# Gated decay-attention layer with quantised context stage and feed-forward block

A Trainium2 kernel in raw Bass, and a series of changes to it. Each change is traced through the code, then its result is given.

A Python `Plan` lists steps once, and one program per engine walks that list and emits its own share with explicit semaphore waits. Sixteen groups of two heads each run "gate", "q" and "k" projections; groups 1 to 14 also run a "v" projection this way. Each projection is seven block products on TensorE from high and low halves split by ScalarE and VectorE, with partial results combined in PSUM banks 0, 1, 2 and the buffer `s7`. Scores, attention and output projection of the previous group are placed in slots between those products, taking PSUM banks from rings whose tokens say when a bank is free. Projection weights arrive on the SP queue in two staging slots, and each reuse of a slot or split buffer waits for a counted token raised after its last read.

## The inputs

The reference program's inputs, by name, type and shape:

~~~text
x: float32 [2, 512, 1024]
ctx_4096: float32 [2, 1024, 1024]
L0_attn_qkv_w: float32 [12288, 1024]
L0_attn_out_w: float32 [1024, 4096]
L0_attn_gate_w: float32 [4096, 1024]
L0_attn_norm_w: float32 [4096]
L0_xattn_x1_scale: float32 [1]
L0_xattn_x1_zp: float32 [1]
L0_xattn_x2_scale: float32 [1]
L0_xattn_x2_zp: float32 [1]
L0_ffn_up: float32 [16, 64, 256]
L0_ffn_down: float32 [16, 256, 64]
L0_ffn_perm: int32 [1024]
~~~

## The kernel

This version passes the check below. Parts that the changes do not touch are left out, as marked.

~~~python
import concourse.bass as bass
from concourse import mybir
from contextlib import ExitStack
F32 = mybir.dt.float32
F16 = mybir.dt.float16
BF16 = mybir.dt.bfloat16
I32 = mybir.dt.int32
ALU = mybir.AluOpType
ACT = mybir.ActivationFunctionType
P = 128
B, S, D = 2, 512, 1024
KT = D // P
ST = S // P
H, HD = 32, 128
GH = 2
NG = H // GH
HT = S // 2
CTX = 1024
FH, FD, FM = 16, 64, 256
FP = FH * FD // P
HALF = 512
W_SCALE = 64.0
G_SCALE = 1.0 / 16.0
EPS = 1e-5
Q_MAX = 255.0
Q_MID = 128.0
ROUND = 1.5 * 2.0 ** 23
LAYER_IDX, N_LAYERS = 1, 32
NSTAGE = 5
NH = 8
POOL_SUMS = (0, 2, 4)
QT = KT // 2
BLK = QT * P
PRODUCTS = {1: (0, 0, 0), 2: (1, 1, 0), 3: (6, 3, 1), 4: (3, 6, 2), 5: (2, 2, 1), 6: (4, 4, 1), 7: (5, 5, 2)}
UNITS = (0, 1, 2, 3)
LAST_UNITS = (0, 2, 1, 3)
AHEAD = 2
LAG = 3
BEHIND = 3
STAGGER = (1, 1)
SCORE_GROUPS = ((0,), (1, 3), (2,))
S_OFF = {0: 0, 1: S, 3: 2 * S - P, 2: 2 * S}
N_SCORES = sum(S - P * j for j in range(ST))
SEMAPHORES = (
    ["const_in", "ones_set", "quant_set", "x_hi", "x_lo", "w_hi", "w_lo", "sig", "silu", "qkv_hi", "qkv_lo",
     "gate_sig", "score_mm", "decayed", "s_hi", "s_lo", "attend_mm", "sq", "gated", "g_hi", "g_lo", "ssq", "out_mm",
     "acc", "ctx_scaled", "ctx_clamped", "row_mm", "row", "norm_mm", "norm_var", "norm_eps", "norm_rstd",
     "resid", "stats", "aggr", "var_eps", "rstd", "shift", "normed", "q1_scaled", "q1_clamped", "q1_n", "q1_tmm",
     "q1_t", "rsum_mm", "rsum", "rowed", "x_mm", "x_acc", "t_mm", "t_copy", "ffn_in", "up_mm", "gelu", "down_mm", "y", "sum_act", "sum1", "sq_pool", "sum2", "sq_last", "total_mm", "mean", "mean2", "var", "var_c",
     "inv", "rs", "y_sub", "y_pool", "y_mul", "stored", "bits_set", "x_t1", "x_t3", "x_t2", "x_t4", "pair_sum",
     "prod_mm", "seeded", "p7_copied", "u3", "c22", "v_mm", "v_copied", "v_sub"]
    + ["stashed", "stash_out"] + [f"ctx_in{b}" for b in range(B)] + [f"pair_in{i}" for i in range(2)] + [f"v_turned{r}" for r in range(GH * 2)] + [f"xm_in{i}" for i in range(4)]
    + [f"raw_in{i}" for i in range(NSTAGE)] + [f"raw_out{i}" for i in range(NSTAGE)]
    + [f"decay_in{i}" for i in range(2)]
    + [f"gathered{b}_{p}" for b in range(B) for p in range(FP)]
)
HELD = ("held", 0)
class Ring:
    def __init__(self, slots, free_at):
        self.slots, self.free_at, self.at = list(slots), free_at, 0
    def take(self):
        assert any(self.free_at[slot] is not HELD for slot in self.slots)
        while self.free_at[self.slots[self.at]] is HELD:
            self.at = (self.at + 1) % len(self.slots)
        slot, self.at = self.slots[self.at], (self.at + 1) % len(self.slots)
        token, self.free_at[slot] = self.free_at[slot], HELD
        return slot, slot, token
    def give(self, slot, token):
        self.free_at[slot] = token
    def join(self, other):
        self.slots += other.slots
class Plan:
    def __init__(self):
# ... lines 74 to 81 left out
        self.ffn_w = None
        self.t_mm, self.t_seeded, self.t_p7, self.t_u3, self.t_c22, self.s7_free = {}, None, None, None, None, None
        self.qk_done, self.qk_free = {}, None
        self.gate_done, self.gate_free = {}, [None] * GH
        self.sig_at, self.sig_free = 0, [None, None]
        self.decay_ready, self.decay_free = {}, [None, None]
        self.v_done, self.v_hl_free, self.v_turned = [None, None], [None, None], [None] * GH * 2
        self.s_ready, self.s_free = None, None
        self.g_done, self.g_free = {}, [None, None]
        self.ssq_done, self.acc_done = ("ones_set", 1), {}
        self.ctx_done, self.stash = [None, None], None
        self.row_done, self.row_free = [None, None], None
        self.q1n_free, self.q1t_free = {}, {}
# ... lines 95 to 100 left out
    def tick(self, name, by=1):
        self.value[name] = self.value.get(name, 0) + by
        return name, self.value[name]
    def add(self, kind, **fields):
        fields["kind"] = kind
        self.steps.append(fields)
        return fields
    def load(self, b, s):
        i, slot, free = self.raw.take()
        self.add("load", b=b, s=s, slot=slot, free=free)
        return i, self.tick(f"raw_in{slot}", 16)
    def load_ffn_weights(self, free):
        for name in ("up", "down"):
            self.add("ffn_load", name=name, free=free)
            self.ffn_w = self.tick("ffn_in", 16)
    def stash_scale(self):
        item = self.stash = self.unsplit.pop(0)
        self.add("stash_scale", slot=item["slot"], landed=item["landed"])
        item["scaled"] = self.tick("ctx_scaled")
# ... lines 120 to 126 left out
    def load_ctx(self, b, free):
        for i in range(2):
            self.add("ctx_load", b=b, i=i, free=free[i], stashed=("stash_out", self.value["stash_out"]))
            self.ctx_done[b] = self.tick(f"ctx_in{b}", 16)
    def load_pair(self, what):
        slot = self.loads % 2
        self.loads += 1
        self.add("pair_load", what=what, slot=slot, free=self.pair_slot_free[slot])
        landed = self.tick(f"pair_in{slot}", 16)
        self.unsplit.append(dict(what=what, slot=slot, landed=landed))
    def split_pair(self, part):
        item = self.unsplit[0]
        wp = self.pairs_split % 2
        if part == 0:
            item["ready"] = {}
            item["s1"], item["s2"], item["s4"] = (self.tick("pair_sum") for _ in range(3))
            self.add("pair_sum", slot=item["slot"], landed=item["landed"], free=self.tmp_free, s1=item["s1"],
                     s2=item["s2"])
        ready = (item["landed"], item["s1"], item["s4"])[part]
        self.add("pair_split", part=part, slot=item["slot"], wp=wp, ready=ready, free=self.wp_free[wp],
                 hi=self.tick("w_hi"))
        lo = self.tick("w_lo")
        for block in ((0, 1), (2, 3), (4, 5, 6))[part]:
            item["ready"][block] = lo
        if part == 2:
            self.pair_slot_free[item["slot"]] = self.tmp_free = lo
            self.w_ready[wp] = item["ready"]
            self.pairs_split += 1
            self.unsplit.pop(0)
    def split_vo(self, part):
        item = self.unsplit[0]
        late = item["what"] == ("o", NG - 1)
        self.add("vo_split", part=part, slot=item["slot"], ready=item["landed"], late=late,
                 free=[self.t_mm[6]] if late else [self.vo_free] + self.v_turned[1:], hi=self.tick("w_hi"))
        lo = self.tick("w_lo")
        if late:
            self.late_ready = lo
        else:
            self.vo_ready = [lo] if part == 0 else [self.vo_ready[0], lo]
        if part == 1:
            self.pair_slot_free[item["slot"]] = lo
            self.unsplit.pop(0)
    def product(self, i):
        wp = self.pairs % 2
        block, x, bank = PRODUCTS[i]
        free = {1: self.bank_free[0], 7: self.bank_free[2], 2: self.t_seeded, 6: self.t_seeded, 5: self.t_u3,
                4: self.t_u3, 3: self.t_c22}[i]
        xb = None if x in self.x_block_met else self.x_block[x]
        self.x_block_met.add(x)
        self.add("product", i=i, wp=wp, free=free, w=self.w_ready[wp][block], x=xb)
        mm = self.t_mm[i] = self.tick("prod_mm")
        if i == 3:
            self.wp_free[wp] = mm
            self.pairs += 1
        return mm
    def seed(self):
        self.add("seed", mm=self.t_mm[1], free=self.bank_free[1])
        self.t_seeded = self.tick("seeded")
    def copy_p7(self):
        self.add("copy_p7", mm=self.t_mm[7], free=self.s7_free)
        self.t_p7 = self.tick("p7_copied")
    def add_u3(self):
        self.add("u3", mm=self.t_mm[6], p7=self.t_p7)
        self.t_u3 = self.tick("u3")
    def add_c22(self):
        self.add("c22", mm=self.t_mm[5])
        self.t_c22 = self.tick("c22")
    def result(self, r):
        place, sign = ((0, 1.0), (1, 1.0), (2, -1.0), (None, -1.0))[r]
        return self.t_c22 if r == 3 else self.t_mm[(2, 3, 4)[r]], place, sign
    def release(self, place, token):
        if place is None:
            self.s7_free = token
        else:
            self.bank_free[place] = token
    def gate_out(self, r):
        done, place, sign = self.result(r)
        self.add("gate_out", r=r, done=done, place=place, sign=sign, free=self.gate_free[r // 2])
        self.gate_done[r // 2] = self.tick("gate_sig")
        self.release(place, self.gate_done[r // 2])
    def silu(self, done, place, sign, dst, dst_free):
        gi = self.sig_at % 2
        self.sig_at += 1
        st = self.add("silu", done=done, place=place, sign=sign, gi=gi, sig_free=self.sig_free[gi], sig=self.tick("sig"),
                      silu=self.tick("silu"), dst=dst, free=dst_free, hi=self.tick("qkv_hi"))
        self.sig_free[gi] = st["silu"]
        return self.tick("qkv_lo")
    def qk_out(self, which, r):
        done, place, sign = self.result(r)
        lo = self.silu(done, place, sign, (which, r), self.qk_free)
        self.release(place, lo)
        self.qk_done[(which, r // 2)] = lo
    def v_out(self, r):
        done, place, sign = self.result(r)
        lo = self.silu(done, place, sign, ("v_unit", r), self.s_free if r == 0 else self.vo_free)
        self.release(place, lo)
        self.add("v_turn", r=r, ready=lo, free=max(self.v_hl_free))
        self.v_turned[r] = self.tick(f"v_turned{r}", 16)
        if r == 0:
            self.s_free = self.v_turned[r]
        if r == 1:
            self.v_done = [[self.v_turned[2:], self.v_turned[:2]] for _ in range(B)]
    def begin_v(self, b):
        (_, bank0, free0), (_, bank1, free1) = self.main_ring.take(), self.main_ring.take()
        return dict(b=b, banks=(bank0, bank1), free=(free0, free1), mm=[None, None])
    def part_v(self, v, part):
        b, half, x = v["b"], part % 2, (0, 2, 1, 3)[part]
        met = x in self.x_block_met
        self.x_block_met.add(x)
        before = (v["free"][0], v["free"][1], v.get("copied"), v.get("sub"))[part]
        mm = self.tick("v_mm")
        self.add("v_part", part=part, b=b, bank=v["banks"][half], block=x, before=before, w=self.vo_ready[part // 2],
                 x=None if met else self.x_block[x])
        if part == 0:
            v["gi"] = self.sig_at % 2
            self.sig_at += 1
            self.add("v_copy", bank=v["banks"][0], mm=mm, gi=v["gi"], free=self.sig_free[v["gi"]])
            v["copied"] = self.tick("v_copied")
        elif part == 1:
            self.add("v_sub", bank=v["banks"][1], mm=mm, gi=v["gi"], copied=v["copied"])
            v["sub"] = self.sig_free[v["gi"]] = self.tick("v_sub")
        else:
            v["mm"][half] = self.vo_free = mm
    def end_v(self, v, half):
        bank = v["banks"][half]
        done = self.silu(v["mm"][half], bank, 1.0, ("v", v["b"], half), self.v_hl_free[v["b"]])
        self.v_done[v["b"]] = [[done]] * GH
        self.main_ring.give(bank, done)
    def values(self, b):
        v = self.begin_v(b)
        self.part_v(v, 0)
        self.part_v(v, 1)
        self.part_v(v, 2)
        self.end_v(v, 0)
        self.part_v(v, 3)
        self.end_v(v, 1)
    def scores(self, n, unit):
        h, b = n * GH + unit // 2, unit % 2
        st = self.add("scores", h=h, b=b, qk=max(self.qk_done[("q", unit // 2)], self.qk_done[("k", unit // 2)]),
                      s_free=self.s_free, decay=self.decay_ready[h % 2], parts=[])
        for _ in SCORE_GROUPS:
            i, bank, free = self.main_ring.take()
            part = dict(bank=bank, free=free, mm=self.tick("score_mm"), decayed=self.tick("decayed"),
                        hi=self.tick("s_hi"))
            self.s_ready = self.tick("s_lo")
            self.main_ring.give(bank, self.s_ready)
            st["parts"].append(part)
        self.qk_free = part["mm"]
        self.decay_free[h % 2] = part["decayed"]
    def attend(self, n, unit):
        h, b = n * GH + unit // 2, unit % 2
        i, bank, free = self.aring.take()
        gi = self.sig_at % 2
        self.sig_at += 1
        st = self.add("attend", h=h, b=b, bank=bank, free=free, s=self.s_ready, v=self.v_done[b][h % GH], gi=gi,
                      mm=self.tick("attend_mm"), sq_free=self.sig_free[gi], sq=self.tick("sq"),
                      gate=self.gate_done[h % GH], gated=self.tick("gated"), g_free=self.g_free[b],
                      hi=self.tick("g_hi"), ssq_before=self.ssq_done)
        self.s_free = st["mm"]
        self.v_hl_free[b] = st["mm"]
        self.gate_free[h % GH] = st["gated"]
        self.g_done[(h % GH, b)] = self.tick("g_lo")
        self.aring.give(bank, self.g_done[(h % GH, b)])
        self.ssq_done = self.sig_free[gi] = self.tick("ssq")
    def out(self, n, b, s, half):
        i, bank, free = self.main_ring.take()
        st = self.add("out", n=n, b=b, s=s, half=half, bank=bank, free=free, w=self.vo_ready[1] if n < NG - 1 else self.late_ready,
                      gated=max(self.g_done[(i, b)] for i in range(GH)), mm=self.tick("out_mm"),
                      before=self.acc_done.get((b, s, half)))
        self.acc_done[(b, s, half)] = self.tick("acc")
        self.main_ring.give(bank, self.acc_done[(b, s, half)])
        self.g_free[b] = st["mm"]
        if n < NG - 1:
            self.vo_free = st["mm"]
    def load_decay(self, h):
        slot = h % 2
        self.add("decay", h=h, free=self.decay_free[slot])
        self.decay_ready[slot] = self.tick(f"decay_in{slot}", 16)
    def x_split(self, block):
        self.add("x_split", block=block, hi=self.tick("x_hi"))
        self.x_block[block] = self.tick("x_lo")
# ... lines 308 to 315 left out
    def norm(self, s, b, ready):
        self.add("stats", b=b, s=s, ready=ready, stats=self.tick("stats"), aggr=self.tick("aggr"),
                 eps=self.tick("var_eps"), rstd=self.tick("rstd"))
        yield None
        st = self.add("normalise", b=b, s=s, rstd=("rstd", self.steps_rstd(b, s)), shift=self.tick("shift"))
        yield self.tick("normed")
    def steps_rstd(self, b, s):
        return next(st["rstd"][1] for st in reversed(self.steps) if st["kind"] == "stats" and (st["b"], st["s"]) == (b, s))
# ... lines 324 to 481 left out
def main_part(plan):
# ... lines 483 to 492 left out
    def load_next():
        if items:
            plan.load_pair(items.pop())
    def split_pair(part):
        if plan.unsplit and plan.unsplit[0]["what"][0] in ("gate", "q", "k", "vt"):
            plan.split_pair(part)
            if part == 2:
                load_next()
    def split_vo():
        plan.split_vo(0)
        plan.split_vo(1)
        load_next()
    def stash():
        plan.stash_scale()
        plan.stash_round()
        load_next()
    def x_load(block):
        plan.add("x_load", block=block)
        plan.tick(f"xm_in{block}", 16)
    def x_sum(name):
        plan.add(name)
        plan.tick(name)
    plan.tick("const_in", 64)
    plan.tick("ones_set")
    x_load(0)
    load_next()
    x_load(1)
    x_load(3)
    load_next()
    x_load(2)
    plan.load_decay(0)
    plan.load_decay(1)
    plan.add("dummy")
    plan.tick("bits_set")
    vs = [plan.begin_v(b) for b in range(B)]
    plan.x_split(0)
    plan.split_vo(0)
    x_sum("x_t1")
    plan.x_split(2)
    for v in vs:
        plan.part_v(v, 0)
    plan.split_vo(1)
    load_next()
    plan.x_split(1)
    for v in vs:
        plan.part_v(v, 1)
    plan.x_split(3)
    for v in vs:
        plan.part_v(v, 2)
    plan.split_pair(0)
    x_sum("x_t3")
    plan.x_split(5)
    x_sum("x_t2")
    plan.add("x_t4", split=plan.x_block[1])
    plan.tick("x_t4")
    plan.split_pair(1)
    split_pair(2)
    for v in vs:
        plan.part_v(v, 3)
    plan.x_split(4)
    plan.x_split(6)
    def product_pair(kind, n, slots):
        def out(r):
            if kind == "v":
                plan.v_out(r)
            elif kind != "gate":
                plan.qk_out(kind, r)
        def fill(place):
            for f in slots.get(place, ()):
                f()
        fill("start")
        plan.product(1)
        plan.seed()
        fill("p1")
        plan.product(7)
        plan.copy_p7()
        fill("p7")
        plan.product(2)
        out(0)
        fill("p2")
        plan.product(6)
        plan.add_u3()
        fill("p6")
        plan.product(5)
        plan.add_c22()
        out(3)
        fill("p5")
        plan.product(4)
        out(2)
        fill("p4")
        plan.product(3)
        out(1)
        fill("p3")
    for n in range(NG):
        first, last, stashing = n == 0, n == NG - 1, 0 < n <= B * KT // 2
        def score(i):
            return lambda: plan.scores(n - 1, UNITS[i])
        def attend(i):
            return lambda: plan.attend(n - 1, UNITS[i])
        def out(*js):
            return [lambda j=j: plan.out(n - 1, j // 8, j // 2 % 4, j % 2) for j in js]
        def part(i):
            return lambda: split_pair(i)
        def value(b):
            return lambda: plan.values(b)
        def gate(r):
            return lambda: plan.gate_out(r)
        product_pair("gate", n, {
            "p7": [lambda v=v, half=half: plan.end_v(v, half) for half in range(2) for v in vs] + [part(0)],
            "p6": [gate(0)],
            "p5": [part(1)],
            "p4": [part(2), lambda: plan.add("quant_consts")],
            "p3": [gate(1)],
        } if first else {
            "start": [score(0)],
            "p1": [part(0)],
            "p7": [attend(0), score(1)],
            "p2": [part(1)],
            "p6": [attend(1), score(2), gate(0)],
            "p5": [part(2)],
            "p4": [attend(2), score(3)],
            "p3": [gate(1), split_vo],
        })
        gate_rest = [gate(3), gate(2)]
        product_pair("q", n, {"p1": gate_rest, "p7": [part(0)], "p6": [part(1)], "p4": [part(2)]} if first else {
            "p1": [attend(3)] + gate_rest + [value(0)],
            "p7": [part(0)],
            "p6": [part(1)],
            "p4": [part(2)],
            "p3": [value(1)],
        } if last else {
            "p1": [attend(3)] + out(0, 1) + gate_rest,
            "p7": [part(0)],
            "p6": out(2, 3) + [part(1)],
            "p5": out(4, 5),
            "p4": [part(2)],
        })
        if not first:
            plan.load_decay(n * GH)
            plan.load_decay(n * GH + 1)
        product_pair("k", n, {"p2": [part(0)], "p5": [part(1)], "p3": [part(2)]} if first else {
            "p1": [split_vo],
            "p6": out(0, 1),
        } if last else {
            "p1": out(6, 7) + ([stash] if stashing else []),
            "p2": [part(0)],
            "p6": out(8, 9),
            "p5": [part(1)] + out(10, 11),
            "p3": [part(2)],
        })
        if not (first or last):
            product_pair("v", n, {
                "p1": out(12, 13),
                "p2": [part(0)],
                "p6": out(14, 15),
                "p5": [part(1)],
                "p3": [part(2)],
            })
def final_part(plan):
    n = NG - 1
    products_over = plan.t_mm[3]
    for slot in range(NSTAGE):
        plan.raw.free_at[slot] = plan.tmp_free if slot == 4 else plan.pair_slot_free[slot // 2]
    late = plan.unsplit[0]["slot"]
    def out(n, *js):
        for j in js:
            plan.out(n, j // 8, j // 2 % 4, j % 2)
# ... lines 660 to 669 left out
    def some(phase, steps):
        for _ in range(steps):
            next(phase, None)
# ... lines 673 to 718 left out
def make_plan():
    plan = Plan()
    main_part(plan)
    final_part(plan)
    return plan
class Chip:
    def __init__(self, nc, stack, dram):
        def sb(name, shape, dt):
            return stack.enter_context(nc.sbuf_tensor(name, shape, dt))
        self.dram = dram
        self.sem = {n: stack.enter_context(nc.semaphore(n)) for n in SEMAPHORES}
# ... lines 730 to 748 left out
        self.ones16 = sb("ones16", [P, P], BF16)
        self.perm_sb = sb("perm_sb", [P, KT], I32)
        self.quant_sb = sb("quant_sb", [P, 4], F32)
        self.qc = sb("quant_consts", [P, 8], F32)
        self.neg_half = sb("neg_half", [P, ST], F32)
        self.stats = sb("stats", [P, B * ST, 2, 6], F32)
        self.small = sb("small", [P, B * ST, 8], F32)
        self.x2p = [a[:, :, :].rearrange("p t d -> p (t d)").rearrange("p (k s) -> p k s", k=KT) for a in self.acc]
        block = [self.xb[:, i].rearrange("p n k s -> p (n k s)") for i in range(7)]
        self.ctx_block = [[block[2 * b + i].bitcast(BF16) for i in range(2)] for b in range(B)]
        self.ctx_q = [[block[2 * b + k // 4].bitcast(BF16)[:, k % 4 * D:(k % 4 + 1) * D] for k in range(KT)]
                      for b in range(B)]
        ffn = self.wp[:, :, :, :, :].rearrange("p w n c m -> p (w n c m)").bitcast(F32)
# ... lines 762 to 782 left out
        self.banks = [stack.enter_context(nc.psum_tensor(f"bank{i}", [P, HALF], F32)) for i in range(8)]
# ... lines 784 to 800 left out
    def pair_blocks(self, part, slot, wp):
        blocks = (slice(0, 2), slice(2, 4), slice(4, 7))[part]
        src = self.sums_pair[:, :] if part == 2 else self.raw_pair[:, slot, blocks]
        return src.rearrange("p c m -> p (c m)"), [self.wp[:, wp, n, blocks].rearrange("p c m -> p (c m)")
                                                    for n in range(2)]
    def stash_of(self, slot):
        raw = self.raw_pair[:, slot].rearrange("p c m -> p (c m)").rearrange("p (k d) -> p k d", k=2)
        return raw, raw.bitcast(BF16)[:, :, 0:D]
    def vo_part(self, part, slot, late):
        src = self.raw_pair[:, slot, 2 * part:2 * part + 2].rearrange("p c m -> p (c m)")
        dst = self.vo_late if late else self.vo
        return src, [dst[:, n, part * D:(part + 1) * D] for n in range(2)]
    def x_source(self, block):
        first, last = slice(0, QT), slice(QT, KT)
        return {0: (self.x2p[0][:, first, :], 1.0, "xm_in0", 16), 1: (self.x2p[0][:, last, :], 1.0, "xm_in3", 16),
                2: (self.t1_32, 1.0, "x_t1", 1), 3: (self.x2p[1][:, last, :], 1.0, "xm_in2", 16),
                4: (self.t2_32, -1.0, "x_t2", 1), 5: (self.x2p[1][:, first, :], 1.0, "x_t3", 1),
                6: (self.x2p[0][:, last, :], 1.0, "x_t4", 1)}[block]
    def placed(self, place):
        return self.s7[:, :] if place is None else self.banks[place][:, :]
# ... lines 821 to 827 left out
    def gate_at(self, st):
        return self.gates[:, st["h"] % GH, st["b"]]
    def small_of(self, st):
        return self.small[:, st["b"] * ST + st["s"]]
    def stats_of(self, st):
        return self.stats[:, st["b"] * ST + st["s"]]
def like(ap, dst):
    return ap if len(dst.shape) == 2 else ap.rearrange("p (b s) -> p b s", b=B)
def until(engine, sem, token):
    if token is not None:
        engine.wait_ge(sem[token[0]], token[1])
def sync_program(sp, c, plan):
    sem = c.sem
    for st in plan.steps:
        kind = st["kind"]
        if kind == "load":
            until(sp, sem, st["free"])
            sp.dma_start(c.raw[st["slot"]][:, :], c.dram["x_n"][st["b"], st["s"]]).then_inc(sem[f"raw_in{st['slot']}"], 16)
        elif kind == "ffn_load":
            until(sp, sem, st["free"])
# ... lines 848 to 852 left out
        elif kind == "pair_load":
            slot = st["slot"]
            until(sp, sem, st["free"])
            sp.dma_start(c.raw_pair[:, slot].rearrange("p (h c) m -> p h (c m)", h=GH),
                         c.pair_source(st["what"])).then_inc(sem[f"pair_in{slot}"], 16)
        elif kind == "v_turn":
            r = st["r"]
            sp.wait_ge(sem["qkv_lo"], st["ready"][1])
            until(sp, sem, st["free"])
            sp.dma_start(c.v_hl[:, r % 2, :, :, :, 1 - r // 2].rearrange("p n b i d -> p (n b i) d"),
                         c.v_units[r], transpose=True).then_inc(sem[f"v_turned{r}"], 16)
        elif kind == "stash_round":
            sp.wait_ge(sem["stashed"], st["done"][1])
            sp.dma_start(c.dram["ctx16"][st["b"]][:, st["i"] * 2 * D:(st["i"] + 1) * 2 * D].rearrange("p (k d) -> p k d", k=2),
                         c.stash_of(st["slot"])[1]).then_inc(sem["stash_out"], 16)
        elif kind == "ctx_load":
            b, i = st["b"], st["i"]
            until(sp, sem, st["free"])
            sp.wait_ge(sem["stash_out"], st["stashed"][1])
            sp.dma_start(c.ctx_block[b][i], c.dram["ctx16"][b][:, i * 4 * D:(i + 1) * 4 * D]
                         ).then_inc(sem[f"ctx_in{b}"], 16)
        elif kind == "x_load":
            b, half = ((0, 0), (1, 0), (1, 1), (0, 1))[st["block"]]
            ks = slice(half * QT, (half + 1) * QT)
            sp.dma_start(c.x2p[b][:, ks, :], c.dram["x_t"][:, ks, b * S:(b + 1) * S]
                         ).then_inc(sem[f"xm_in{st['block']}"], 16)
def three(pe, out, pairs):
    n = 3 * len(pairs)
    m = 0
    for (a_hi, a_lo), (b_hi, b_lo) in pairs:
        for a, b in ((a_hi, b_hi), (a_hi, b_lo), (a_lo, b_hi)):
            m += 1
            last = pe.matmul(out, a, b, start=m == 1, stop=m == n)
    return last
def tensor_program(pe, c, plan):
    sem = c.sem
    for st in plan.steps:
# ... lines 890 to 909 left out
        elif kind == "v_part":
# ... lines 911 to 916 left out
            for i in range(2):
                cols, out = slice((2 * b + i) * P, (2 * b + i + 1) * P), bank[:, i * GH * HD:(i + 1) * GH * HD]
                plain = first and i == 0
                for k in range(QT):
# ... lines 921 to 924 left out
                    mm = pe.matmul(out, x_lo, w_hi, start=False, stop=k == QT - 1, skip_group_check=True)
            mm.then_inc(sem["v_mm"])
        elif kind == "scores":
            q, k = (c.units[name][:, st["h"] % GH, :, b] for name in ("q", "k"))
# ... lines 929 to 935 left out
                    width += n
                mm.then_inc(sem["score_mm"])
        elif kind == "attend":
            bank = c.banks[st["bank"]]
            until(pe, sem, st["free"])
            pe.wait_ge(sem["s_lo"], st["s"][1])
            for token in st["v"]:
                until(pe, sem, token)
            for j in range(ST):
                at = slice(S_OFF[j], S_OFF[j] + S - P * j)
                vh, vl = (c.v_hl[:, j // 2, n, b, j % 2, st["h"] % GH] for n in range(2))
                sh, sl = c.s_hl[:, 0, at], c.s_hl[:, 1, at]
                pe.matmul(bank[:, j * P:S], vh, sh, start=j == 0, stop=False)
                pe.matmul(bank[:, j * P:S], vh, sl, start=False, stop=False)
# ... lines 950 to 961 left out
        elif kind == "context_row":
            pe.wait_ge(sem["quant_set"], 1)
            pe.wait_ge(sem[f"ctx_in{b}"], st["ready"][1])
            for half, part in enumerate(st["parts"]):
                bank, outs = c.banks[part["bank"]], slice(half * HALF, (half + 1) * HALF)
# ... lines 967 to 1026 left out
        elif kind == "total":
# ... lines 1028 to 1036 left out
            pe.wait_ge(sem["y"], st["y"][1])
            pe.matmul(tot1, c.ones32[:, :], y, start=first and not st["last"], stop=st["last"]).then_inc(sem["total_mm"])
            pe.wait_ge(sem["sq_last"], st["sq"][1])
            pe.matmul(tot2, c.ones32[:, :], sq, start=first and not st["last"], stop=st["last"]).then_inc(sem["total_mm"])
def scalar_program(act, c, plan):
    sem, d = c.sem, c.dram
# ... lines 1043 to 1045 left out
    for st in plan.steps:
        kind = st["kind"]
        b = st.get("b")
        if kind == "pair_split":
            src, (hi, _) = c.pair_blocks(st["part"], st["slot"], st["wp"])
            until(act, sem, st["free"])
            act.wait_ge(sem[st["ready"][0]], st["ready"][1])
            act.activation(hi, src, ACT.Copy, scale=W_SCALE).then_inc(sem["w_hi"])
        elif kind == "vo_split":
            src, (hi, _) = c.vo_part(st["part"], st["slot"], st["late"])
            for token in st["free"]:
                until(act, sem, token)
            act.wait_ge(sem[st["ready"][0]], st["ready"][1])
            act.activation(hi, src, ACT.Copy, scale=W_SCALE).then_inc(sem["w_hi"])
        elif kind == "x_split":
            src, sign, name, value = c.x_source(st["block"])
            src = src.rearrange("p k s -> p (k s)") if len(src.shape) == 3 else src
            act.wait_ge(sem[name], value)
            act.activation(c.xb[:, st["block"], 0].rearrange("p k s -> p (k s)"), src, ACT.Copy,
                           scale=sign).then_inc(sem["x_hi"])
        elif kind == "seed":
            act.wait_ge(sem["prod_mm"], st["mm"][1])
            until(act, sem, st["free"])
            act.activation(c.banks[1][:, :], c.banks[0][:, :], ACT.Copy).then_inc(sem["seeded"])
        elif kind == "copy_p7":
            act.wait_ge(sem["prod_mm"], st["mm"][1])
            until(act, sem, st["free"])
            act.activation(c.s7[:, :], c.banks[2][:, :], ACT.Copy).then_inc(sem["p7_copied"])
        elif kind == "gate_out":
            r = st["r"]
# ... lines 1076 to 1084 left out
        elif kind == "silu":
# ... lines 1086 to 1090 left out
            until(act, sem, st["free"])
            act.activation(dst, like(src, dst), ACT.Copy).then_inc(sem["qkv_hi"])
        elif kind == "scores":
            for group, part in zip(SCORE_GROUPS, st["parts"]):
# ... lines 1095 to 1097 left out
                act.activation(c.s_hl[:, 0, at:at + width], c.banks[part["bank"]][:, 0:width], ACT.Copy,
                               scale=1.0).then_inc(sem["s_hi"])
        elif kind == "attend":
            bank = c.banks[st["bank"]]
            act.wait_ge(sem["attend_mm"], st["mm"][1])
            until(act, sem, st["sq_free"])
            act.activation(c.sig32[st["gi"]][:, :], bank[:, :], ACT.Square).then_inc(sem["sq"])
            act.wait_ge(sem["gated"], st["gated"][1])
            until(act, sem, st["g_free"])
            act.activation(c.g_hl[b][:, st["h"] % GH, 0], bank[:, :], ACT.Copy, scale=G_SCALE).then_inc(sem["g_hi"])
        elif kind == "stash_scale":
            src, _ = c.stash_of(st["slot"])
            act.wait_ge(sem[f"pair_in{st['slot']}"], st["landed"][1])
            act.wait_ge(sem["quant_set"], 1)
            act.activation(src, src, ACT.Relu, bias=c.z2, scale=c.inv2).then_inc(sem["ctx_scaled"])
        elif kind == "normalise":
            x, sm = c.acc[b][:, st["s"], :], c.small_of(st)
            act.wait_ge(sem["shift"], st["shift"][1])
            act.activation(x, x, ACT.Identity, bias=sm[:, 7:8], scale=sm[:, 3:4]).then_inc(sem["normed"])
        elif kind == "quantise":
            act.wait_ge(sem["normed"], st["x"][1])
            act.wait_ge(sem["quant_set"], 1)
            until(act, sem, st["free"])
            act.activation(c.raw[st["slot"]][:, :], c.acc[b][:, st["s"], :], ACT.Identity, bias=c.z1,
                           scale=c.inv1).then_inc(sem["q1_scaled"])
        elif kind == "q1_transpose":
            act.wait_ge(sem["q1_tmm"], st["mm"][1])
            until(act, sem, st["dst_free"])
            act.activation(c.q1_t[b][st["s"] % 2][:, :, :].rearrange("p k s -> p (k s)"),
                           c.banks[st["bank"]][:, :].bitcast(BF16), ACT.Copy).then_inc(sem["q1_t"])
        elif kind == "x2_store":
            raw = c.raw[st["slot"]]
            for half, part in enumerate(st["parts"]):
                act.wait_ge(sem["t_mm"], part["mm"][1])
                until(act, sem, st["free"])
                act.activation(raw[:, half * HALF:(half + 1) * HALF], c.banks[part["bank"]][:, :],
                               ACT.Copy).then_inc(sem["t_copy"])
            act.wait_ge(sem["t_copy"], part["copy"][1])
            cols = slice(st["s"] * P, (st["s"] + 1) * P)
# ... lines 1137 to 1159 left out
def vector_program(dve, c, plan):
# ... lines 1161 to 1165 left out
    def split_low(src, scale, hi, lo):
        return dve.scalar_tensor_tensor(out=lo, in0=src, scalar=scale, in1=hi, op0=ALU.mult, op1=ALU.subtract)
    for st in plan.steps:
        kind = st["kind"]
        b = st.get("b")
        if kind == "pair_split":
            src, (hi, lo) = c.pair_blocks(st["part"], st["slot"], st["wp"])
            dve.wait_ge(sem["w_hi"], st["hi"][1])
            split_low(src, W_SCALE, hi, lo).then_inc(sem["w_lo"])
        elif kind == "vo_split":
            src, (hi, lo) = c.vo_part(st["part"], st["slot"], st["late"])
            dve.wait_ge(sem["w_hi"], st["hi"][1])
            split_low(src, W_SCALE, hi, lo).then_inc(sem["w_lo"])
        elif kind == "x_t1":
            dve.wait_ge(sem["xm_in0"], 16)
            dve.wait_ge(sem["xm_in1"], 16)
            dve.tensor_tensor(c.t1_32.rearrange("p (k s) -> p k s", k=QT), c.x2p[0][:, 0:QT, :], c.x2p[1][:, 0:QT, :],
                              ALU.subtract).then_inc(sem["x_t1"])
        elif kind == "x_t3":
            t3 = c.x2p[1][:, 0:QT, :]
            dve.wait_ge(sem["xm_in2"], 16)
            dve.wait_ge(sem["x_t1"], 1)
            dve.tensor_tensor(t3, c.x2p[1][:, QT:KT, :], t3, ALU.subtract).then_inc(sem["x_t3"])
        elif kind == "x_split":
            src, sign, _, _ = c.x_source(st["block"])
            src = src.rearrange("p k s -> p (k s)") if len(src.shape) == 3 else src
            hi, lo = (c.xb[:, st["block"], n].rearrange("p k s -> p (k s)") for n in range(2))
            dve.wait_ge(sem["x_hi"], st["hi"][1])
            split_low(src, sign, hi, lo).then_inc(sem["x_lo"])
        elif kind == "u3":
            bank = c.banks[2]
            dve.wait_ge(sem["prod_mm"], st["mm"][1])
            dve.wait_ge(sem["p7_copied"], st["p7"][1])
            dve.tensor_tensor(bank[:, :], c.banks[1][:, :], c.s7[:, :], ALU.add).then_inc(sem["u3"])
        elif kind == "c22":
            dve.wait_ge(sem["prod_mm"], st["mm"][1])
            dve.tensor_tensor(c.s7[:, :], c.banks[1][:, :], c.s7[:, :], ALU.add).then_inc(sem["c22"])
        elif kind == "v_sub":
            bank = c.banks[st["bank"]]
            dve.wait_ge(sem["v_copied"], st["copied"][1])
            dve.wait_ge(sem["v_mm"], st["mm"][1])
            dve.tensor_tensor(bank[:, :], c.sig32[st["gi"]][:, :], bank[:, :], ALU.subtract).then_inc(sem["v_sub"])
        elif kind == "silu":
            src, (hi, lo) = c.placed(st["place"]), c.split_target(st["dst"])
# ... lines 1210 to 1341 left out
        elif kind == "last_shift":
            if b == 1:
                y = c.x2p[b][:, st["p"], :]
                dve.wait_ge(sem["mean"], st["mean"][1])
                dve.tensor_tensor(y, y, c.sums[b][0], ALU.subtract).then_inc(sem["y_sub"])
        elif kind == "last_scale":
            y = c.x2p[b][:, st["p"], :]
# ... lines 1349 to 1351 left out
def gpsimd_program(pool, c, plan):
    sem, d = c.sem, c.dram
    for st in plan.steps:
# ... lines 1355 to 1361 left out
            pool.tensor_tensor(s3, a11, a21, ALU.add)
            pool.tensor_tensor(a21, a21, a22, ALU.add).then_inc(sem["pair_sum"])
            pool.wait_ge(sem["pair_sum"], st["s1"][1])
            pool.tensor_tensor(s2, a11, a21, ALU.add).then_inc(sem["pair_sum"])
            pool.wait_ge(sem["pair_sum"], st["s2"][1])
            pool.tensor_tensor(s4, a12, s2, ALU.add).then_inc(sem["pair_sum"])
        elif kind == "x_t2":
            pool.wait_ge(sem["x_t1"], 1)
            pool.wait_ge(sem["xm_in2"], 16)
            pool.tensor_tensor(c.t2_32.rearrange("p (k s) -> p k s", k=QT), c.t1_32.rearrange("p (k s) -> p k s", k=QT),
                               c.x2p[1][:, QT:KT, :], ALU.add).then_inc(sem["x_t2"])
        elif kind == "x_t4":
            t4 = c.x2p[0][:, QT:KT, :]
            pool.wait_ge(sem["x_t2"], 1)
            pool.wait_ge(sem["x_lo"], st["split"][1])
            pool.tensor_tensor(t4, c.t2_32.rearrange("p (k s) -> p k s", k=QT), t4, ALU.subtract).then_inc(sem["x_t4"])
        elif kind == "attend":
            pool.wait_ge(sem["sq"], st["sq"][1])
            pool.wait_ge(sem[st["ssq_before"][0]], st["ssq_before"][1])
            pool.tensor_tensor(c.ssq[:, b], c.ssq[:, b], c.sig32[st["gi"]][:, :], ALU.add).then_inc(sem["ssq"])
        elif kind == "row_scale":
            sm = c.small_of(st)
            pool.wait_ge(sem["norm_var"], st["var"][1])
            pool.tensor_tensor(sm[:, 5:6], sm[:, 4:5], c.neg_half[:, 0:1], ALU.pow).then_inc(sem["norm_rstd"])
        elif kind == "stats":
            sm = c.small_of(st)
            pool.wait_ge(sem["aggr"], st["aggr"][1])
            pool.tensor_scalar(sm[:, 2:3], sm[:, 1:2], EPS, None, ALU.add).then_inc(sem["var_eps"])
            pool.wait_ge(sem["var_eps"], st["eps"][1])
            pool.tensor_tensor(sm[:, 3:4], sm[:, 2:3], c.neg_half[:, 0:1], ALU.pow).then_inc(sem["rstd"])
        elif kind == "gather":
            p = st["p"]
            for token in st["stored"]:
                pool.wait_ge(sem[token[0]], token[1])
            pool.wait_ge(sem["const_in"], 64)
            pool.wait_ge(sem["t_mm"], st["over"][1])
            pool.indirect_dma_start(c.x2p[b][:, p, :], None, d["scratch"][b],
                                    bass.IndirectOffsetOnAxis(ap=c.perm_sb[:, p:p + 1], axis=0)
# ... lines 1400 to 1434 left out
def kernel(x, ctx_4096, L0_attn_qkv_w, L0_attn_out_w, L0_attn_gate_w, L0_attn_norm_w, L0_xattn_x1_scale,
# ... lines 1436 to 1439 left out
    def rows(a):
        return np.ascontiguousarray(a)
# ... lines 1442 to 1466 left out
    dram = {n: nc.dram_tensor(n, a.shape, mybir.dt.from_np(a.dtype), kind="ExternalInput").ap() for n, a in data.items()}
    dram["out"] = [nc.dram_tensor(f"out_t{b}", (D, S), F32, kind="ExternalOutput").ap() for b in range(B)]
    dram["ctx16"] = [nc.dram_tensor(f"ctx16_{b}", (P, KT * D), BF16, kind="Internal").ap() for b in range(B)]
    dram["scratch"] = [nc.dram_tensor(f"x2_t{b}", (D, S), F32, kind="Internal").ap() for b in range(B)]
# ... lines 1471 to 1474 left out
~~~

## The check

Each version is built for the chip and then run in the instruction-level simulator with its race detector on. The run must end, and the outputs must be finite and agree with the reference within bounds. A version can fail by a data race (a PSUM bank conflict among them), a semaphore race, a deadlock, NaN or inf, wrong values, a read of memory that it has not written, or a refusal by the build. The simulator fills memory that was never written with NaN and refuses most reads of bytes that still belong to an earlier tile.

## Change 1, to the kernel above

~~~diff
--- before.py
+++ after.py
@@ -1186,6 +1186,16 @@
             dve.wait_ge(sem["xm_in2"], 16)
             dve.wait_ge(sem["x_t1"], 1)
             dve.tensor_tensor(t3, c.x2p[1][:, QT:KT, :], t3, ALU.subtract).then_inc(sem["x_t3"])
+        elif kind == "x_t2":
+            dve.wait_ge(sem["x_t1"], 1)
+            dve.wait_ge(sem["xm_in2"], 16)
+            dve.tensor_tensor(c.t2_32.rearrange("p (k s) -> p k s", k=QT), c.t1_32.rearrange("p (k s) -> p k s", k=QT),
+                              c.x2p[1][:, QT:KT, :], ALU.add).then_inc(sem["x_t2"])
+        elif kind == "x_t4":
+            t4 = c.x2p[0][:, QT:KT, :]
+            dve.wait_ge(sem["x_t2"], 1)
+            dve.wait_ge(sem["x_lo"], st["split"][1])
+            dve.tensor_tensor(t4, c.t2_32.rearrange("p (k s) -> p k s", k=QT), t4, ALU.subtract).then_inc(sem["x_t4"])
         elif kind == "x_split":
             src, sign, _, _ = c.x_source(st["block"])
             src = src.rearrange("p k s -> p (k s)") if len(src.shape) == 3 else src
@@ -1365,16 +1375,6 @@
             pool.tensor_tensor(s2, a11, a21, ALU.add).then_inc(sem["pair_sum"])
             pool.wait_ge(sem["pair_sum"], st["s2"][1])
             pool.tensor_tensor(s4, a12, s2, ALU.add).then_inc(sem["pair_sum"])
-        elif kind == "x_t2":
-            pool.wait_ge(sem["x_t1"], 1)
-            pool.wait_ge(sem["xm_in2"], 16)
-            pool.tensor_tensor(c.t2_32.rearrange("p (k s) -> p k s", k=QT), c.t1_32.rearrange("p (k s) -> p k s", k=QT),
-                               c.x2p[1][:, QT:KT, :], ALU.add).then_inc(sem["x_t2"])
-        elif kind == "x_t4":
-            t4 = c.x2p[0][:, QT:KT, :]
-            pool.wait_ge(sem["x_t2"], 1)
-            pool.wait_ge(sem["x_lo"], st["split"][1])
-            pool.tensor_tensor(t4, c.t2_32.rearrange("p (k s) -> p k s", k=QT), t4, ALU.subtract).then_inc(sem["x_t4"])
         elif kind == "attend":
             pool.wait_ge(sem["sq"], st["sq"][1])
             pool.wait_ge(sem[st["ssq_before"][0]], st["ssq_before"][1])
~~~

The change moves the `x_t2` and `x_t4` steps from `gpsimd_program` to `vector_program`, with the same operands, waits and semaphore increments. Two things are to be checked: whether each semaphore these steps wait on is raised by work that does not itself wait behind them in the Vector queue, and whether `x_t4` overwrites `x2p[0][:, QT:KT, :]` only after both reads for `x_split` block 1.

In `main_part` the `x_t2` and `x_t4` steps stand after `x_t1`, after `x_split` of blocks 0, 2, 1, 3 and 5, and after `x_t3`. `x_t2` waits for `x_t1` at 1, raised earlier on the same Vector queue, and for `xm_in2` at 16, which `x_t3` has already waited for there. `x_t4` waits for `x_t2`, raised by the step before it, and for `x_lo`, which `x_split` raises on this queue. VectorE is strict FIFO, so each count comes from a finished load or from a step in front. `x_split(4)` and `x_split(6)`, which need the two results, stand later in the plan. No circle can form.

`x_lo` is ticked 1 for block 0, 2 for block 2 and 3 for block 1, so `split=plan.x_block[1]` means `x_lo` at 3. Block 1 has two reads: the ScalarE copy that raises `x_hi`, and `split_low`, which waits for that `x_hi` before it reads and raises `x_lo`. A count of 3 follows both reads. `x_t4` then rewrites `x2p[0][:, QT:KT, :]` element for element.

Verdict: it passes the check.

Result: the version passed the check.

## Change 2, on top of change 1

This one passes the check and is taken as given; a later change starts from it.

~~~diff
--- before.py
+++ after.py
@@ -138,7 +138,7 @@
         item = self.unsplit[0]
         wp = self.pairs_split % 2
         if part == 0:
-            item["ready"] = {}
+            item["ready"] = self.w_ready[wp] = {}
             item["s1"], item["s2"], item["s4"] = (self.tick("pair_sum") for _ in range(3))
             self.add("pair_sum", slot=item["slot"], landed=item["landed"], free=self.tmp_free, s1=item["s1"],
                      s2=item["s2"])
@@ -148,9 +148,8 @@
         lo = self.tick("w_lo")
         for block in ((0, 1), (2, 3), (4, 5, 6))[part]:
             item["ready"][block] = lo
-        if part == 2:
+        if len(item["ready"]) == 7:
             self.pair_slot_free[item["slot"]] = self.tmp_free = lo
-            self.w_ready[wp] = item["ready"]
             self.pairs_split += 1
             self.unsplit.pop(0)
     def split_vo(self, part):
@@ -518,8 +517,8 @@
     load_next()
     x_load(1)
     x_load(3)
+    x_load(2)
     load_next()
-    x_load(2)
     plan.load_decay(0)
     plan.load_decay(1)
     plan.add("dummy")
@@ -528,30 +527,24 @@
     plan.x_split(0)
     plan.split_vo(0)
     x_sum("x_t1")
-    plan.x_split(2)
-    for v in vs:
-        plan.part_v(v, 0)
     plan.split_vo(1)
     load_next()
+    plan.x_split(2)
     plan.x_split(1)
-    for v in vs:
-        plan.part_v(v, 1)
     plan.x_split(3)
-    for v in vs:
-        plan.part_v(v, 2)
+    for part in range(2):
+        for v in vs:
+            plan.part_v(v, part)
     plan.split_pair(0)
     x_sum("x_t3")
     plan.x_split(5)
+    plan.split_pair(2)
+    for v in vs:
+        plan.part_v(v, 2)
     x_sum("x_t2")
     plan.add("x_t4", split=plan.x_block[1])
     plan.tick("x_t4")
-    plan.split_pair(1)
-    split_pair(2)
-    for v in vs:
-        plan.part_v(v, 3)
-    plan.x_split(4)
-    plan.x_split(6)
-    def product_pair(kind, n, slots):
+    def product_pair(kind, n, slots, order=(1, 7, 2, 6, 5, 4, 3)):
         def out(r):
             if kind == "v":
                 plan.v_out(r)
@@ -561,28 +554,22 @@
             for f in slots.get(place, ()):
                 f()
         fill("start")
-        plan.product(1)
-        plan.seed()
-        fill("p1")
-        plan.product(7)
-        plan.copy_p7()
-        fill("p7")
-        plan.product(2)
-        out(0)
-        fill("p2")
-        plan.product(6)
-        plan.add_u3()
-        fill("p6")
-        plan.product(5)
-        plan.add_c22()
-        out(3)
-        fill("p5")
-        plan.product(4)
-        out(2)
-        fill("p4")
-        plan.product(3)
-        out(1)
-        fill("p3")
+        met = set()
+        for i in order:
+            fill(f"to{i}")
+            plan.product(i)
+            met.add(i)
+            if i == 1:
+                plan.seed()
+            elif i == 7:
+                plan.copy_p7()
+            elif i == 5:
+                plan.add_c22()
+            if i in (6, 7) and {6, 7} <= met:
+                plan.add_u3()
+            if i in (2, 5, 4, 3):
+                out({2: 0, 5: 3, 4: 2, 3: 1}[i])
+            fill(f"p{i}")
     for n in range(NG):
         first, last, stashing = n == 0, n == NG - 1, 0 < n <= B * KT // 2
         def score(i):
@@ -597,56 +584,68 @@
             return lambda: plan.values(b)
         def gate(r):
             return lambda: plan.gate_out(r)
+        def end_v(b, half):
+            return lambda: plan.end_v(vs[b], half)
         product_pair("gate", n, {
-            "p7": [lambda v=v, half=half: plan.end_v(v, half) for half in range(2) for v in vs] + [part(0)],
-            "p6": [gate(0)],
-            "p5": [part(1)],
-            "p4": [part(2), lambda: plan.add("quant_consts")],
-            "p3": [gate(1)],
+            "p1": [lambda: plan.x_split(4)],
+            "p2": [part(1), load_next, lambda: plan.x_split(6)],
+            "to6": [lambda: plan.part_v(vs[0], 3)],
+            "p6": [lambda: plan.part_v(vs[1], 3), gate(0), part(0), end_v(0, 0)],
+            "p5": [gate(3), end_v(1, 0), part(1)],
+            "p4": [gate(2), part(2)],
+            "p3": [gate(1), lambda: plan.add("quant_consts")],
         } if first else {
-            "start": [score(0)],
-            "p1": [part(0)],
+            "p1": ([score(0)] if n == 1 else []) + [part(0)],
             "p7": [attend(0), score(1)],
             "p2": [part(1)],
             "p6": [attend(1), score(2), gate(0)],
             "p5": [part(2)],
             "p4": [attend(2), score(3)],
             "p3": [gate(1), split_vo],
-        })
+        }, (1, 2, 7, 6, 5, 4, 3) if first else (1, 7, 2, 6, 5, 4, 3))
         gate_rest = [gate(3), gate(2)]
-        product_pair("q", n, {"p1": gate_rest, "p7": [part(0)], "p6": [part(1)], "p4": [part(2)]} if first else {
+        product_pair("q", n, {
+            "p7": [part(0)],
+            "p6": [part(1)],
+            "p5": [end_v(0, 1)],
+            "p4": [part(2)],
+        } if first else {
             "p1": [attend(3)] + gate_rest + [value(0)],
             "p7": [part(0)],
             "p6": [part(1)],
             "p4": [part(2)],
             "p3": [value(1)],
         } if last else {
-            "p1": [attend(3)] + out(0, 1) + gate_rest,
-            "p7": [part(0)],
-            "p6": out(2, 3) + [part(1)],
+            "p1": [attend(3)] + gate_rest,
+            "p2": [part(0)] + out(0, 1),
+            "p6": [part(1)],
+            "p7": out(2, 3),
             "p5": out(4, 5),
             "p4": [part(2)],
-        })
+        }, (1, 2, 6, 7, 5, 4, 3) if not (first or last) else (1, 7, 2, 6, 5, 4, 3))
         if not first:
             plan.load_decay(n * GH)
             plan.load_decay(n * GH + 1)
-        product_pair("k", n, {"p2": [part(0)], "p5": [part(1)], "p3": [part(2)]} if first else {
+        product_pair("k", n, {
+            "p7": [part(0)],
+            "p6": [end_v(1, 1)],
+            "p5": [part(1), part(2)],
+        } if first else {
             "p1": [split_vo],
             "p6": out(0, 1),
         } if last else {
             "p1": out(6, 7) + ([stash] if stashing else []),
             "p2": [part(0)],
-            "p6": out(8, 9),
-            "p5": [part(1)] + out(10, 11),
-            "p3": [part(2)],
+            "p6": out(8, 9) + [part(1)],
+            "p5": out(10, 11) + [part(2)],
         })
         if not (first or last):
             product_pair("v", n, {
                 "p1": out(12, 13),
                 "p2": [part(0)],
-                "p6": out(14, 15),
-                "p5": [part(1)],
-                "p3": [part(2)],
+                "p6": out(14, 15) + [part(1)],
+                "p5": [part(2)],
+                "p4": [lambda: plan.scores(n, UNITS[0])],
             })
 def final_part(plan):
     n = NG - 1
~~~

## Change 3, to the kernel above

~~~diff
--- before.py
+++ after.py
@@ -48,8 +48,8 @@
      "resid", "stats", "aggr", "var_eps", "rstd", "shift", "normed", "q1_scaled", "q1_clamped", "q1_n", "q1_tmm",
      "q1_t", "rsum_mm", "rsum", "rowed", "x_mm", "x_acc", "t_mm", "t_copy", "ffn_in", "up_mm", "gelu", "down_mm", "y", "sum_act", "sum1", "sq_pool", "sum2", "sq_last", "total_mm", "mean", "mean2", "var", "var_c",
      "inv", "rs", "y_sub", "y_pool", "y_mul", "stored", "bits_set", "x_t1", "x_t3", "x_t2", "x_t4", "pair_sum",
-     "prod_mm", "seeded", "p7_copied", "u3", "c22", "v_mm", "v_copied", "v_sub"]
-    + ["stashed", "stash_out"] + [f"ctx_in{b}" for b in range(B)] + [f"pair_in{i}" for i in range(2)] + [f"v_turned{r}" for r in range(GH * 2)] + [f"xm_in{i}" for i in range(4)]
+     "prod_mm", "seeded", "p7_copied", "u3", "c22", "v_mm", "v_copied", "v_sub", "v_turned"]
+    + ["stashed", "stash_out"] + [f"ctx_in{b}" for b in range(B)] + [f"pair_in{i}" for i in range(2)] + [f"xm_in{i}" for i in range(4)]
     + [f"raw_in{i}" for i in range(NSTAGE)] + [f"raw_out{i}" for i in range(NSTAGE)]
     + [f"decay_in{i}" for i in range(2)]
     + [f"gathered{b}_{p}" for b in range(B) for p in range(FP)]
@@ -85,7 +85,7 @@
         self.gate_done, self.gate_free = {}, [None] * GH
         self.sig_at, self.sig_free = 0, [None, None]
         self.decay_ready, self.decay_free = {}, [None, None]
-        self.v_done, self.v_hl_free, self.v_turned = [None, None], [None, None], [None] * GH * 2
+        self.v_done, self.v_hl_free = [None, None], [None, None]
         self.s_ready, self.s_free = None, None
         self.g_done, self.g_free = {}, [None, None]
         self.ssq_done, self.acc_done = ("ones_set", 1), {}
@@ -157,7 +157,7 @@
         item = self.unsplit[0]
         late = item["what"] == ("o", NG - 1)
         self.add("vo_split", part=part, slot=item["slot"], ready=item["landed"], late=late,
-                 free=[self.t_mm[6]] if late else [self.vo_free] + self.v_turned[1:], hi=self.tick("w_hi"))
+                 free=self.t_mm[6] if late else self.vo_free, hi=self.tick("w_hi"))
         lo = self.tick("w_lo")
         if late:
             self.late_ready = lo
@@ -221,11 +221,11 @@
         lo = self.silu(done, place, sign, ("v_unit", r), self.s_free if r == 0 else self.vo_free)
         self.release(place, lo)
         self.add("v_turn", r=r, ready=lo, free=max(self.v_hl_free))
-        self.v_turned[r] = self.tick(f"v_turned{r}", 16)
+        self.v_done = [self.tick("v_turned", 16)] * B
         if r == 0:
-            self.s_free = self.v_turned[r]
+            self.s_free = self.v_done[0]
         if r == 1:
-            self.v_done = [[self.v_turned[2:], self.v_turned[:2]] for _ in range(B)]
+            self.vo_free = self.v_done[0]
     def begin_v(self, b):
         (_, bank0, free0), (_, bank1, free1) = self.main_ring.take(), self.main_ring.take()
         return dict(b=b, banks=(bank0, bank1), free=(free0, free1), mm=[None, None])
@@ -249,9 +249,8 @@
             v["mm"][half] = self.vo_free = mm
     def end_v(self, v, half):
         bank = v["banks"][half]
-        done = self.silu(v["mm"][half], bank, 1.0, ("v", v["b"], half), self.v_hl_free[v["b"]])
-        self.v_done[v["b"]] = [[done]] * GH
-        self.main_ring.give(bank, done)
+        self.v_done[v["b"]] = self.silu(v["mm"][half], bank, 1.0, ("v", v["b"], half), self.v_hl_free[v["b"]])
+        self.main_ring.give(bank, self.v_done[v["b"]])
     def values(self, b):
         v = self.begin_v(b)
         self.part_v(v, 0)
@@ -278,7 +277,7 @@
         i, bank, free = self.aring.take()
         gi = self.sig_at % 2
         self.sig_at += 1
-        st = self.add("attend", h=h, b=b, bank=bank, free=free, s=self.s_ready, v=self.v_done[b][h % GH], gi=gi,
+        st = self.add("attend", h=h, b=b, bank=bank, free=free, s=self.s_ready, v=self.v_done[b], gi=gi,
                       mm=self.tick("attend_mm"), sq_free=self.sig_free[gi], sq=self.tick("sq"),
                       gate=self.gate_done[h % GH], gated=self.tick("gated"), g_free=self.g_free[b],
                       hi=self.tick("g_hi"), ssq_before=self.ssq_done)
@@ -860,7 +859,7 @@
             sp.wait_ge(sem["qkv_lo"], st["ready"][1])
             until(sp, sem, st["free"])
             sp.dma_start(c.v_hl[:, r % 2, :, :, :, 1 - r // 2].rearrange("p n b i d -> p (n b i) d"),
-                         c.v_units[r], transpose=True).then_inc(sem[f"v_turned{r}"], 16)
+                         c.v_units[r], transpose=True).then_inc(sem["v_turned"], 16)
         elif kind == "stash_round":
             sp.wait_ge(sem["stashed"], st["done"][1])
             sp.dma_start(c.dram["ctx16"][st["b"]][:, st["i"] * 2 * D:(st["i"] + 1) * 2 * D].rearrange("p (k d) -> p k d", k=2),
@@ -939,8 +938,7 @@
             bank = c.banks[st["bank"]]
             until(pe, sem, st["free"])
             pe.wait_ge(sem["s_lo"], st["s"][1])
-            for token in st["v"]:
-                until(pe, sem, token)
+            until(pe, sem, st["v"])
             for j in range(ST):
                 at = slice(S_OFF[j], S_OFF[j] + S - P * j)
                 vh, vl = (c.v_hl[:, j // 2, n, b, j % 2, st["h"] % GH] for n in range(2))
@@ -1053,8 +1051,7 @@
             act.activation(hi, src, ACT.Copy, scale=W_SCALE).then_inc(sem["w_hi"])
         elif kind == "vo_split":
             src, (hi, _) = c.vo_part(st["part"], st["slot"], st["late"])
-            for token in st["free"]:
-                until(act, sem, token)
+            until(act, sem, st["free"])
             act.wait_ge(sem[st["ready"][0]], st["ready"][1])
             act.activation(hi, src, ACT.Copy, scale=W_SCALE).then_inc(sem["w_hi"])
         elif kind == "x_split":
~~~

The change replaces the four `v_turned{r}` semaphores with one `v_turned`, and carries single tokens in `v_done`, `s_free` and `vo_free`. Two things are to be checked: whether `vo_free` still holds `vo_split` back until the transposes have read `v_units`, and whether the `s_free` count taken at `r == 0` proves that transpose complete while other transposes increment the same semaphore.

A "v" pair emits `v_out` for r = 0, 3, 2, 1, so in the first such pair the planned counts of `v_turned` are 16, 32, 48 and 64. At `r == 1` the token for 64 becomes `vo_free`, and the next `split_vo`, at "p3" of the following "gate" pair, carries it. With four transposes of 16 each, 64 needs all of them complete. The first place holds.

At `r == 0`, `s_free` becomes the token for 16, and the next `scores` step carries it to guard ScalarE's write into `s_hl`, the storage that `v_out` claims for unit 0 with the same `s_free`. On SP each `v_turn` waits for its `qkv_lo` count and for an attend token, never for an earlier transpose, so all four may be in flight. The DMA page of the Trainium skill says that completion is not FIFO per issuing engine. The sixteen increments may therefore include some from the r = 1 transpose, planned as 64, while r = 0 is still reading. The wait passes for either, and on hardware too ScalarE can overwrite unit 0 early.

Verdict: it fails with a semaphore race.

Result: the version failed with a semaphore race.

~~~text
SemaphoreRace: Activation (I-12511) waits for semaphore $186 v_turned >= 16, which can be met by SP (I-85) (incremented it to 16) and also by SP (I-94) (incremented it to 64): on hardware the wait may pass after either.
~~~

## Change 4, on top of change 2

~~~diff
--- before.py
+++ after.py
@@ -626,11 +626,7 @@
         if not first:
             plan.load_decay(n * GH)
             plan.load_decay(n * GH + 1)
-        product_pair("k", n, {
-            "p7": [part(0)],
-            "p6": [end_v(1, 1)],
-            "p5": [part(1), part(2)],
-        } if first else {
+        product_pair("k", n, {"p2": [part(0)], "p5": [part(1)], "p3": [part(2)]} if first else {
             "p1": [split_vo],
             "p6": out(0, 1),
         } if last else {
~~~

The change gives the first "k" pair the slots `part(0)` at "p2", `part(1)` at "p5" and `part(2)` at "p3", in place of a table that also held `end_v(1, 1)`. Two things are to be checked: whether the next pair's `w_ready` blocks are all split before its products use them, and whether both halves of `v_hl` for each batch are written before `attend` reads them.

The first "k" pair runs in the default order 1, 7, 2, 6, 5, 4, 3. "p2" splits blocks 0 and 1, "p5" splits 2 and 3, and "p3" splits 4, 5 and 6. `fill("p3")` runs before `product_pair` returns, and group 0 has no "v" pair, so all seven blocks have tokens before the "gate" pair of group 1 begins. The first place holds.

For group 0, `v_hl` is filled by the `silu` steps of `end_v`. The tables keep `end_v(0, 0)`, `end_v(1, 0)` and `end_v(0, 1)`, while the removed entry held `end_v(1, 1)`. In group 1's "gate" pair, `attend(1)` takes unit 1, which is head 0 and batch 1. Its token `v_done[1]` is the one left by `end_v(1, 0)`, so its wait is met with only half 0 written. The loop reads `c.v_hl[:, j // 2, n, b, j % 2, st["h"] % GH]`; at j = 2 that is half 1 of batch 1. The `v_turn` transposes into `v_hl` come later, in the "v" pair of group 1, and wait for attend matmuls. TensorE therefore reads part of the split value buffer that nothing has written.

Verdict: it reads memory that it has not written, or goes out of bounds.

Result: the version read memory that it had not written, or went out of bounds.

~~~text
RuntimeError: Attempt to read data for sbuf tensor v_split (id: 20) accessed memory that's uninitialized
~~~
